# A change to a kernel

A Trainium2 kernel in raw Bass. Each change is traced through the code before it is run; then its result is given, and at the end why.

## The inputs

The reference program's inputs, by name, type and shape:

~~~text
x: float32 [625, 1024]
src: int32 [20625]
dst: int32 [20625]
edge_type_8: int32 [20625]
L0_gnn_weight: float32 [8, 1024, 1024]
L0_gnn_root: float32 [1024, 1024]
L0_gnn_bias: float32 [1024]
L0_gnn_w_gate: float32 [2048, 1024]
L0_gnn_b_gate: float32 [1024]
L0_ffn_weight_int8: int8 [1024, 1024]
L0_ffn_weight_scale: float32 [1024, 1]
L0_ffn_bias: float32 [1024]
L1_gnn_W: float32 [1024, 1024]
L1_gnn_b: float32 [1024]
L1_ffn_router_w: float32 [1024, 8]
L1_ffn_w1: float32 [8, 1024, 256]
L1_ffn_b1: float32 [8, 256]
L1_ffn_w2: float32 [8, 256, 1024]
L1_ffn_b2: float32 [8, 1024]
L1_ffn_sw1: float32 [1024, 256]
L1_ffn_sb1: float32 [256]
L1_ffn_sw2: float32 [256, 1024]
L1_ffn_sb2: float32 [1024]
~~~

## The kernel

This version passes the check below. Parts that the changes do not touch are left out, as marked.

~~~python
from contextlib import ExitStack
import numpy as np
import concourse.bass as bass
from concourse import mybir
F32 = mybir.dt.float32
F32R = mybir.dt.float32r
BF16 = mybir.dt.bfloat16
I32 = mybir.dt.int32
I8 = mybir.dt.int8
ALU = mybir.AluOpType
ACT = mybir.ActivationFunctionType
AX = mybir.AxisListType.X
N, D, R, E = 625, 1024, 8, 20625
P, C = 125, 5
NPAD = 626
HV = ((0, 314), (314, 312))
RI = R * N
TILES = 162
TG = 9
DUMMY = N * RI
ACCN = 128 * 24416
NACC = 2
CAP = 196
EPS = 1e-5
MAGIC = 12582912.0
RT = 10
SW = 2048
NHE = 3
NB = 8
KPACE = 4
ZPER = 4
class Queue:
    def __init__(self, sem):
        self.sem, self.n, self.items = sem, 0, []
    def __call__(self, fn, *waits, inc=True):
        self.items.append((waits, fn, (self.sem, 1) if inc else None))
        if inc:
            self.n += 1
        return (self.sem, self.n)
    def dma(self, sem, fn, *waits):
        self.items.append((waits, fn, (sem[0], 16)))
        sem[1] += 16
        return (sem[0], sem[1])
    def wait(self, *waits):
        self.items.append((waits, None, None))
    def emit(self, eng):
        seen = {}
# ... lines 48 to 56 left out
def gnn_ffn_kernel(nc, x, src, dst, typ, w_root, w_rel, w_gate, w_gnn, w_e1, w_e2, w_s1, w_s2, w_int8,
                   rbias, gbias, wscale, fbias, nbias, router, b1, b2, out):
    hd = nc.dram_tensor("h_scratch", (R, 2, P, C * 512), F32, kind="Internal").ap()
    xnd = nc.dram_tensor("xn_scratch", (P, C * D), F32, kind="Internal").ap()
    zxd = nc.dram_tensor("zx_scratch", (2, P, C * 512), F32, kind="Internal").ap()
    keyd = nc.dram_tensor("key_scratch", (TILES, 128), F32, kind="Internal").ap()
    accd = [nc.dram_tensor(f"adj_scratch{i}", (ACCN, 1), F32, kind="Internal").ap() for i in range(NACC)]
    x_v = x.rearrange("(c p) d -> p c d", p=P)
    out_v = out.rearrange("(c p) d -> p c d", p=P)
    with ExitStack() as ctx:
        def sb(name, shape, dt, where=ctx):
            return where.enter_context(nc.sbuf_tensor(name, shape, dt))
        def sem(name):
            return ctx.enter_context(nc.semaphore(name))
        def dsem(name):
            return [sem(name), 0]
        PE, DV, AC, PO, SP = (Queue(sem(f"done_{n}")) for n in ("pe", "dve", "act", "pool", "sp"))
        xTh = sb("xTh", [128, 8, NPAD], F32R)
        xTl = sb("xTl", [128, 8, NPAD], F32R)
        U = sb("U", [P, C, D], F32)
        stage = sb("stage", [128, 2, SW], F32)
        rh = sb("rh", [128, RT, 512], F32R)
        rl = sb("rl", [128, RT, 512], F32R)
        AT = sb("AT", [P, C, N], F32R)
        BA = sb("BA", [P, D], F32)
        BB = sb("BB", [P, D], F32)
        ident = sb("ident", [128, 128], F32)
        identb = sb("identb", [128, 128], BF16)
        onesf = sb("onesf", [128, 128], F32)
        ones2 = sb("ones2", [P, 2], F32R)
        st = sb("st", [P, C, 2, 6], F32)
        mv = sb("mv", [P, C, 2], F32)
        sm = sb("sm", [P, 8, C], F32)
        rc = sb("rc", [P, R, C], F32)
        epst = sb("epst", [P, 1], F32)
        deg = sb("deg", [P, 4, C], F32)
        zsc = sb("zsc", [P, 1], F32)
        qs = sb("qs", [P, 8], F32)
        triu = sb("triu", [128, 128], F32)
        wt8 = sb("wt8", [P, 8], F32)
        W8a = sb("W8a", [128, 4, D // 4], I32)
        ps = ctx.enter_context(nc.psum_tensor("ps", [128, NB, 512], F32))
        ph1 = ExitStack()
        He = sb("He", [P, NHE, 512], F32, ph1)
        crow = sb("crow", [1, N], F32, ph1)
# ... lines 102 to 104 left out
        Ar = sb("Ar", [P, 2, C, N], F32R, ph1)
        ph1.close()
        ph0 = ExitStack()
        sb("hole0", [P, NHE, 512], F32, ph0)
# ... lines 109 to 112 left out
        KR = sb("KR", [128, 2, TG * 128], F32, ph0)
        EQ = sb("EQ", [128, TG, 128], BF16, ph0)
# ... lines 115 to 121 left out
        Z = sb("Z", [128, 1526], F32, ph0)
        ph0.close()
        ph3 = ExitStack()
        uTh = sb("uTh", [128, 8, NPAD], F32R, ph3)
        uTl = sb("uTl", [128, 8, NPAD], F32R, ph3)
        sb("hole3", [P, 2 * C * D - 16 * NPAD], F32, ph3)
        X = sb("X", [P, C, D], F32, ph3)
        xch = sb("xch", [P, D], F32, ph3)
        ph3.close()
        ph4 = ExitStack()
        Wb = sb("Wb", [128, 8, D], BF16, ph4)
        xq = sb("xq", [P, C, D], BF16, ph4)
        xqT = sb("xqT", [128, 8, N], BF16, ph4)
        ph4.close()
        ph4 = ExitStack()
        sb("hole4", [128, 3 * C * D], F32, ph4)
        W8b = sb("W8b", [128, 4, D // 4], I32, ph4)
        ph4.close()
        ph5 = ExitStack()
        gh = sb("gh", [P, C, D], F32R, ph5)
        gl = sb("gl", [P, C, D], F32R, ph5)
        ph5.close()
        ph6 = ExitStack()
        hm = sb("hm", [128, 2, 2, NPAD], F32, ph6)
# ... lines 146 to 155 left out
        MK = sb("MK", [P, 2, C, 8], F32, ph6)
# ... lines 157 to 165 left out
        def bank():
            while turn[0] % NB in held:
                turn[0] += 1
            b = turn[0] % NB
            turn[0] += 1
            held.add(b)
            return b, readers[b]
        def free(b, *tokens):
            held.discard(b)
            readers[b] = tokens
        groups, tile_group = [], []
        s_ld = [dsem("s_ld0"), dsem("s_ld1")]
        loaded, nload = [], [0]
        used, nsplit, ntile, done_tiles = {}, [0], [0], [0]
        hi_done, lo_done = [], []
        def add_group(src_ap, n, rows, waits):
            for t in range(n):
                tile_group.append((len(groups), t))
            groups.append((src_ap, n, rows, waits))
        def load_group():
            g = nload[0]
            if g >= len(groups):
                return
            src_ap, n, rows, waits = groups[g]
            before = ()
            if g >= 2:
                last = max(i for i, (gg, _) in enumerate(tile_group) if gg == g - 2)
                before = (hi_done[last], lo_done[last])
            loaded.append(SP.dma(s_ld[g % 2], lambda e, g=g: e.dma_start(stage[0:rows, g % 2, 0:n * 512], src_ap),
                                 *before, *waits()))
            nload[0] += 1
            if g >= 3:
                zero_some(ZPER)
        def split_tile():
            i = nsplit[0]
            if i >= len(tile_group):
                return
            g, t = tile_group[i]
            rows, n = groups[g][2], groups[g][1]
            s = stage[0:rows, g % 2, t * 512:(t + 1) * 512]
            h, l = rh[0:rows, i % RT, :], rl[0:rows, i % RT, :]
            free_slot = (used[i - RT],) if i >= RT else ()
            a = AC(lambda e: e.copy(h, s), loaded[g], *free_slot)
            b = DV(lambda e: e.tensor_tensor(l, s, h.bitcast(F32), ALU.subtract), a)
            hi_done.append(a)
            lo_done.append(b)
            nsplit[0] += 1
            if t == n - 1:
                load_group()
        def split_ahead():
            while done_tiles[0] in used:
                done_tiles[0] += 1
            while nsplit[0] < min(done_tiles[0] + RT, len(tile_group)):
                split_tile()
        def next_tile():
            split_ahead()
            i = ntile[0]
            ntile[0] += 1
            return i, rh[:, i % RT, :], rl[:, i % RT, :], lo_done[i]
        no = lambda: ()
        h_stored = {}
        for q in range(4):
            add_group(w_root[q], 4, 128, no)
        for q in range(4 * R):
            add_group(w_rel[q], 4, 128, no)
        for hf in range(2):
# ... lines 232 to 237 left out
        for hf in range(2):
# ... lines 239 to 246 left out
        for n in range(9):
            if n < 8:
                add_group(w1_of(order[n + 1]), 4, 128, no)
            add_group(w2_of(order[n]), 4, 128, no)
        t_ones = PO(lambda e: e.memset(onesf[:], 1.0))
        t_z = PO(lambda e: e.memset(Z[:], 0.0))
        t_id = PO(lambda e: e.affine_select(out=ident[:], in_=onesf[:], pattern=[[-1, 128]], compare_op=ALU.is_equal,
                                            fill=0.0, base=0, channel_multiplier=1), t_ones)
        t_tri = PO(lambda e: e.affine_select(out=tri[:], in_=onesf[:], pattern=[[-1, 128]], compare_op=ALU.is_gt,
                                             fill=0.0, base=0, channel_multiplier=1), t_ones)
        t_dum = PO(lambda e: e.iota(dum[:], pattern=[[0, 1]], base=DUMMY, channel_multiplier=1,
                                    allow_small_or_imprecise_dtypes=True))
        t_triu = PO(lambda e: e.affine_select(out=triu[:], in_=onesf[:], pattern=[[1, 128]], compare_op=ALU.is_gt,
                                              fill=0.0, base=0, channel_multiplier=-1), t_ones)
        t_wt8 = PO(lambda e: e.iota(wt8[:], pattern=[[-1, 8]], base=8, channel_multiplier=0,
                                    allow_small_or_imprecise_dtypes=True))
        t_eps = DV(lambda e: e.memset(epst[:], EPS))
        t_o2 = DV(lambda e: e.tensor_copy(ones2[:], onesf[0:P, 0:2]), t_ones)
        t_idb = DV(lambda e: e.tensor_copy(identb[:], ident[:]), t_id)
        t_zsc = DV(lambda e: e.memset(zsc[:], 0.0))
        t_pad = [AC(lambda e, t=t: e.activation(t[:, :, N:NPAD], onesf[:, 0:8].unsqueeze(2), ACT.Copy, scale=0.0), t_ones)
                 for t in (xTh, xTl)]
        s_x = [dsem(f"s_x{c}") for c in range(C)]
        t_x = [SP.dma(s_x[c], lambda e, c=c: e.dma_start(U[:, c, :], x_v[:, c, :])) for c in range(C)]
        s_e = dsem("s_e")
        t_erz = [DV(lambda e, i=i: e.memset(er[i][:], 0)) for i in range(3)]
        s_key = dsem("s_key")
        for i, a in enumerate((src, dst, typ)):
            AC.dma(s_e, lambda e, i=i, a=a: e.dma_start(er[i][:, 0, :], a[0:10368].rearrange("(p q) -> p q", q=128)),
                   t_erz[i])
            AC.dma(s_e, lambda e, i=i, a=a: e.dma_start(er[i][0:80, 1, :], a[10368:20608].rearrange("(p q) -> p q", q=128)))
            t_e = AC.dma(s_e, lambda e, i=i, a=a: e.dma_start(er[i][80:81, 1, 0:17], a[20608:20625].rearrange("(p q) -> p q", q=17)))
        s_b = [dsem("s_ba"), dsem("s_bb")]
# ... lines 280 to 282 left out
        load_group()
        s_z = dsem("s_z")
        zeros = [(accd[i].rearrange("(p a b) o -> p a (b o)", p=128, a=16), a) for i in range(NACC) for a in range(16)]
        t_zero = (s_z[0], 16 * len(zeros))
        def zero_some(n):
            for v, a in zeros[:n]:
                SP.dma(s_z, lambda e, v=v, a=a: e.dma_start(v[:, a, :], Z[:]), t_z)
            del zeros[:n]
        class Norm:
            def __init__(self, source, dst, th, tl, after=()):
                self.source, self.dst, self.th, self.tl, self.after = source, dst, th, tl, after
                self.t_stat, self.t_norm, self.t_turn, self.t_pe = {}, {}, {}, {}
            def stats(self, c, hf, *ready):
                src = self.source[:, c, hf * 512:(hf + 1) * 512]
                self.t_stat[c, hf] = DV(lambda e: e.bn_stats(st[:, c, hf, :], src), *ready)
            def norm(self, c, *ready):
                t = DV(lambda e: e.bn_aggr(mv[:, c, :], st[:, c, :, :].rearrange("p a b -> p (a b)")),
                       self.t_stat[c, 0], self.t_stat[c, 1])
                var = mv[:, c, 1:2]
                s, y, a = (sm[:, i, c:c + 1] for i in range(3))
                t = AC(lambda e: e.activation(s, var, ACT.Sqrt, bias=epst[:, 0:1]), t, t_eps)
                t = DV(lambda e: e.reciprocal(y, s), t)
                t = DV(lambda e: e.scalar_tensor_tensor(out=a, in0=var, scalar=EPS, in1=y, op0=ALU.add, op1=ALU.mult), t)
                t = DV(lambda e: e.scalar_tensor_tensor(out=a, in0=a, scalar=-0.5, in1=y, op0=ALU.mult, op1=ALU.mult), t)
                t = DV(lambda e: e.scalar_tensor_tensor(out=sm[:, 3, c:c + 1], in0=a, scalar=1.5, in1=y, op0=ALU.add, op1=ALU.mult), t)
                self.t_norm[c] = DV(lambda e: e.tensor_scalar(self.dst[:, c, :], self.source[:, c, :], mv[:, c, 0:1],
                                                              sm[:, 3, c:c + 1], ALU.subtract, ALU.mult), t, *ready)
            def turn(self, c, *ready):
                self.t_turn[c], self.t_pe[c] = turn_chunk(self.dst, self.th, self.tl, c,
                                                          ready or (self.t_norm[c],), self.after)
        def turn_chunk(source, th, tl, c, ready, after=()):
            for q in range(2):
                b, w = bank()
                def go(e, q=q, b=b):
                    for j in range(4):
                        k = 4 * q + j
                        ins = e.transpose(ps[:, b, j * P:(j + 1) * P], source[:, c, k * 128:(k + 1) * 128], ident[0:P, 0:P])
                    return ins
                t = PE(go, *ready, *w, t_id)
                pv = ps[:, b, 0:4 * P].rearrange("p (k n) -> p k n", k=4)
                h = th[:, 4 * q:4 * q + 4, c * P:(c + 1) * P]
                l = tl[:, 4 * q:4 * q + 4, c * P:(c + 1) * P]
                a = AC(lambda e, h=h, pv=pv: e.copy(h, pv), t, *after)
                d = DV(lambda e, h=h, l=l, pv=pv: e.tensor_tensor(l, pv, h.bitcast(F32), ALU.subtract), a)
                free(b, a, d)
            return d, t
        def inv_sqrt(a, t):
            t = AC(lambda e: e.activation(a[:, 1, :], a[:, 0, :], ACT.Sqrt), t)
            t = DV(lambda e: e.reciprocal(a[:, 2, :], a[:, 1, :]), t)
            t = DV(lambda e: e.tensor_tensor(a[:, 1, :], a[:, 2, :], a[:, 2, :], ALU.mult), t)
            t = DV(lambda e: e.tensor_tensor(a[:, 1, :], a[:, 1, :], a[:, 0, :], ALU.mult), t)
            t = DV(lambda e: e.tensor_scalar(a[:, 1, :], a[:, 1, :], -0.5, 1.5, ALU.mult, ALU.add), t)
            return DV(lambda e: e.tensor_tensor(a[:, 3, :], a[:, 2, :], a[:, 1, :], ALU.mult), t)
        def accumulate(banks, K, first, last, stat, after=(), each=None, pace=None):
            done = {}
            tiles = {}
            def product(k, c, inc):
                if k not in tiles:
                    tiles[k] = next_tile()
                i, mh, ml, ready = tiles[k]
                b, w = banks[c]
                sh, sl, rows = stat(k, c)
                parts = [(sh, mh), (sh, ml)] + ([(sl, mh)] if sl is not None else [])
                def go(e):
                    for n, (a, m) in enumerate(parts):
                        ins = e.matmul(ps[0:P, b, :], a, m[0:rows, :], start=(first and k == 0 and n == 0),
                                       stop=(last and k == K - 1 and n == len(parts) - 1))
                    return ins
                pre = after(c) if callable(after) else after
                return PE(go, ready, *pre, *(w if first and k == 0 else ()), inc=inc)
            if each is None:
                for k in range(K):
                    for c in range(C):
                        done[c] = product(k, c, inc=(c == C - 1 or k == K - 1))
                    used[tiles[k][0]] = done[C - 1]
                    if pace:
                        pace(k)
            else:
                for c in range(C):
                    for k in range(K):
                        t = product(k, c, inc=(c == C - 1 or k == K - 1))
                        if c == C - 1:
                            used[tiles[k][0]] = t
                    done[c] = t
                    each(c, t)
            return [done[c] for c in range(C)]
        def x_stat(k, c):
            return xTh[:, k, c * P:(c + 1) * P], xTl[:, k, c * P:(c + 1) * P], 128
        s_xn = dsem("s_xn")
        n1 = Norm(U, U, xTh, xTl, tuple(t_pad))
        def n1_norm(c):
            for hf in range(2):
                n1.stats(c, hf, t_x[c])
            n1.norm(c)
        for c in range(3):
            n1_norm(c)
        n1.turn(0)
        n1.turn(1)
        def edge_keys():
            t_k0 = DV(lambda e: e.scalar_tensor_tensor(out=kr0[:], in0=er[0][:], scalar=float(RI), in1=er[1][:],
                                                       op0=ALU.mult, op1=ALU.add), t_e)
            t_k1 = DV(lambda e: e.scalar_tensor_tensor(out=kr1[:], in0=er[2][:], scalar=float(N), in1=kr0[:],
                                                       op0=ALU.mult, op1=ALU.add), t_k0)
            t_key = PO(lambda e: e.affine_select(out=kr1[:, 1, :], in_=kr1[:, 1, :], pattern=[[-1, 128]],
                                                 compare_op=ALU.is_ge, fill=float(DUMMY + 128), base=E - 10368 - 1,
                                                 channel_multiplier=-128), t_k1)
            t_keyd = PO.dma(s_key, lambda e: e.dma_start(keyd.rearrange("(g p) q -> p g q", g=2), kr1[:]), t_key, t_k1)
            b, w = bank()
            for g in range(2):
                t = PE(lambda e, g=g, b=b: e.transpose(ps[:, b, g * 81:(g + 1) * 81], kr1[:, g, :], ident[0:81, 0:81]),
                       t_key, t_id, *w)
            t_kc = DV(lambda e, b=b: e.tensor_copy(kc[:], ps[:, b, 0:TILES]), t)
            free(b, t_kc)
            return t_keyd, t_kc
# ... lines 397 to 401 left out
        def key_load(g):
            w = (kr_free[g - 2],) if g >= 2 else ()
            kr_loaded[g] = AC.dma(s_kr[g % 2], lambda e: e.dma_start(
                KR[:, g % 2, :], keyflat[g * TG * 128:(g + 1) * TG * 128].partition_broadcast(128)), keys[0], *w)
        acc_last = [None] * NACC
        def key_group(g):
# ... lines 408 to 420 left out
            for n in range(g * TG, (g + 1) * TG):
                k = n % NACC
                w = (acc_last[k],) if acc_last[k] else ()
                acc_last[k] = PO.dma(s_acc[k], lambda e, n=n, k=k: e.indirect_dma_start(
                    accd[k], bass.IndirectOffsetOnAxis(ap=idx[:, n:n + 1], axis=0), cnt[:, n:n + 1], None,
                    compute_op=ALU.add), t, t1, t_zero, *w)
        NG = TILES // TG
        keys = []
        def root_chunk(c, t):
            if c + 3 < C:
                n1_norm(c + 3)
            if c + 2 < C:
                n1.turn(c + 2)
            if c == 2:
                keys.extend(edge_keys())
                key_load(0)
                key_load(1)
        s_he = [dsem(f"s_he{i}") for i in range(NHE)]
        he = [0]
        he_free = [()] * NHE
        kg = [0]
        def key_pace(k):
            g = kg[0]
            if k % KPACE == 0 and g < NG:
                key_group(g)
                if g + 2 < NG:
                    key_load(g + 2)
                kg[0] += 1
        u_done = {}
# ... lines 450 to 484 left out
        def load_adj(r):
            t = (a_done[r - 1],) if r else ()
            for k in range(NACC):
                t = (PO.dma(s_ac, lambda e, k=k: e.dma_start(
                    acb[:].rearrange("p (c i) -> p c i", c=C),
                    accd[k][0:N * RI, :].rearrange("(c p f) o -> p c (f o)", c=C, p=P)[:, :, r * N:(r + 1) * N],
                    accum_op=ALU.add if k else ALU.bypass), acc_last[0], acc_last[1], *t),)
            acc_loaded[r] = t
        def sum_adj(r):
            w = (a_used[r - 2], tot_done[r - 2]) if r >= 2 else ()
            arv = Ar[:, r % 2, :, :].rearrange("p c i -> p (c i)")
            a_done[r] = DV(lambda e: e.tensor_copy(arv, acb[:]), *acc_loaded[r], *w)
            flat = Atot[:].rearrange("p c i -> p (c i)")
            arf = arv.bitcast(F32)
            if r == 0:
                tot_done[r] = PO(lambda e: e.tensor_copy(flat, arf), a_done[r])
            else:
                tot_done[r] = PO(lambda e: e.tensor_tensor(flat, flat, arf, ALU.add), a_done[r], tot_done[r - 1])
        def a_stat(r):
            return lambda k, c: (Ar[:, r % 2, k, c * P:(c + 1) * P], None, P)
        u_turn, u_pe = {}, {}
        def n_turn(c):
            u_turn[c], u_pe[c] = turn_chunk(U, uTh, uTl, c, (u_done[c, 0], u_done[c, 1]), u_over)
# ... lines 508 to 515 left out
        def turn_adjacency():
            t = tot_done[R - 1]
            for c in range(C):
                t = PO(lambda e, c=c: e.tensor_tensor(Atot[:, c, c * P:(c + 1) * P], Atot[:, c, c * P:(c + 1) * P],
                                                      ident[0:P, 0:P], ALU.add), t)
            t_self = t
            out = []
            for ic in range(C):
                (b, w), (b_, w_) = bank(), bank()
                def turn_adj(e, ic=ic, b=b, b_=b_):
                    for jc in range(C):
                        o = ps[0:P, b, jc * P:(jc + 1) * P] if jc < 4 else ps[0:P, b_, 0:P]
                        ins = e.transpose(o, Atot[:, jc, ic * P:(ic + 1) * P], ident[0:P, 0:P])
                    return ins
                t = PE(turn_adj, t_self, *w, *w_)
                t1 = AC(lambda e, ic=ic, b=b: e.copy(AT[:, ic, 0:4 * P], ps[0:P, b, 0:4 * P]), t)
                t2 = AC(lambda e, ic=ic, b=b_: e.copy(AT[:, ic, 4 * P:N], ps[0:P, b, 0:P]), t)
                free(b, t1)
                free(b_, t2)
                out += [t1, t2]
            d = DV(lambda e: e.tensor_reduce(deg[:, 0, :], Atot[:], AX, ALU.add), t_self)
            return out, inv_sqrt(deg, d), d
        load_adj(0)
        sum_adj(0)
        load_adj(1)
        u_over = ()
        for r in range(R):
            (b, w), (b_, w_) = bank(), bank()
            def counts(e, b=b, b_=b_, r=r):
                for o, (n0, nn) in ((b, (0, 314)), (b_, (313, 312))):
                    for j in range(C):
                        ins = e.matmul(ps[0:1, o, 0:nn], ones2[:, 0:1], Ar[:, r % 2, j, n0:n0 + nn], start=(j == 0), stop=(j == C - 1))
                return ins
            t = PE(counts, a_done[r], t_o2, *w, *w_)
            pre = (crow_read,) if r else ()
            t1 = DV(lambda e, b=b: e.tensor_scalar(crow[:, 0:314], ps[0:1, b, 0:314], 1.0, None, ALU.max), t, *pre)
            t2 = DV(lambda e, b=b_: e.tensor_scalar(crow[:, 314:N], ps[0:1, b, 1:312], 1.0, None, ALU.max), t)
# ... lines 553 to 555 left out
            def columns(e, b=rc_bank[0]):
                for c in range(C):
                    ins = e.matmul(ps[0:P, b, c:c + 1], crow[:, c * P:(c + 1) * P], onesf[0:1, 0:1], start=True, stop=True)
                return ins
            for hf in range(2):
# ... lines 561 to 567 left out
                elif r < R - 1:
                    done = accumulate(banks, C, True, True, a_stat(r), after=(a_done[r],))
                else:
                    done = accumulate(banks, C, True, True, a_stat(r), after=(a_done[r],), each=lambda c, t: u_chunk(c, t, banks))
                    a_used[r] = done[-1]
                    split_ahead()
                    break
                for c in range(C):
                    b = banks[c][0]
                    cols = slice(hf * 512, (hf + 1) * 512)
                    t = DV(lambda e, b=b, c=c, cols=cols, r=r: e.scalar_tensor_tensor(
                        out=U[:, c, cols], in0=ps[0:P, b, :], scalar=rc[:, r, c:c + 1], in1=U[:, c, cols],
                        op0=ALU.mult, op1=ALU.add), done[c], t_rc, u_done[c, hf])
                    u_done[c, hf] = t
                    free(b, t)
                if hf == 0 and r == R - 1:
                    t_AT, t_dinv, t_deg = turn_adjacency()
                    u_over = (*t_AT, t_deg, crow_read, a_used[R - 2], *[f for s in range(NHE) for f in he_free[s]])
                if hf == 1:
                    a_used[r] = done[-1]
                if hf == 0 and r + 1 < R:
                    sum_adj(r + 1)
                    if r + 2 < R:
                        load_adj(r + 2)
        x_free = (a_used[R - 1],)
        s_xr = dsem("s_xr")
        t_xr = SP.dma(s_xr, lambda e: e.dma_start(X[:].rearrange("p c d -> p (c d)"), xnd), t_xnd, *x_free)
        s_xc, s_zc = dsem("s_xc"), dsem("s_zc")
        t_prep, t_gap = {}, {}
        def prepare():
            lx = lz = x_free + (u_done[0, 0],)
            for c in range(C):
                a = AC(lambda e, c=c: e.activation(U[:, c, :], U[:, c, :], ACT.Tanh), u_pe[c])
                t_gap[c] = DV(lambda e, c=c: e.tensor_tensor(U[:, c, :], U[:, c, :], X[:, c, :], ALU.subtract), a, t_xr)
                l = SP.dma(s_xc, lambda e, c=c: e.dma_start(xch[:], x_v[:, c, :]), *lx)
                p = PO(lambda e, c=c: e.tensor_tensor(X[:, c, :], X[:, c, :], xch[:], ALU.add), l, t_gap[c])
                lx = (p,)
                for hf in range(2):
                    l = SP.dma(s_zc, lambda e, c=c, hf=hf: e.dma_start(
                        BA[:, hf * 512:(hf + 1) * 512], zxd[hf].rearrange("p (c n) -> p c n", c=C)[:, c, :]),
                        *lz, *h_stored[R, hf])
                p2 = PO(lambda e, c=c: e.tensor_tensor(BA[:], U[:, c, :], BA[:], ALU.mult), l, t_gap[c])
                t_prep[c] = PO(lambda e, c=c: e.tensor_tensor(X[:, c, :], X[:, c, :], BA[:], ALU.add), p, p2)
                lz = (t_prep[c],)
        def u_stat(k, c):
            return uTh[:, k, c * P:(c + 1) * P], uTl[:, k, c * P:(c + 1) * P], 128
        x1 = {}
        def z_out(hf, c, b, t):
            cols = slice(hf * 512, (hf + 1) * 512)
            t = DV(lambda e: e.tensor_tensor(U[:, c, cols], ps[0:P, b, :], U[:, c, cols], ALU.mult), t, t_prep[c])
            free(b, t)
            x1[c, hf] = DV(lambda e: e.tensor_tensor(X[:, c, cols], X[:, c, cols], U[:, c, cols], ALU.add), t, t_prep[c])
        n2 = Norm(X, U, None, None)
        banks = [bank() for _ in range(C)]
        def z0(c, t):
            if c == 0:
                n_turn(C - 1)
            if c == 2:
                prepare()
        done = accumulate(banks, 8, True, True, u_stat, after=lambda c: (u_turn[c],), each=z0)
        split_ahead()
        for c in range(C):
            z_out(0, c, banks[c][0], done[c])
        for c in range(C):
            n2.stats(c, 0, x1[c, 0])
        s_w8 = dsem("s_w8")
        SP.dma(s_w8, lambda e: e.dma_start(W8a[:].rearrange("p k n -> p (k n)"), w_int8[:, 0:1024]))
        t_w8 = SP.dma(s_w8, lambda e: e.dma_start(W8b[:].rearrange("p k n -> p (k n)"), w_int8[:, 1024:2048]), *t_prep.values())
        t_ws = SP.dma(s_b[0], lambda e: e.dma_start(BA[:], wscale.partition_broadcast(P)), *t_prep.values())
        t_fb = SP.dma(s_b[1], lambda e: e.dma_start(BB[:], fbias.partition_broadcast(P)), *t_prep.values())
        banks2 = [bank() for _ in range(C)]
        t_max, t_xf = {}, {}
        def z1(c, t):
            z_out(1, c, banks2[c][0], t)
            n2.stats(c, 1, x1[c, 1])
            n2.norm(c)
            t_max[c] = DV(lambda e: e.tensor_reduce(sm[:, 4, c:c + 1], U[:, c, :], AX, ALU.max, apply_absolute_value=True), n2.t_norm[c])
            t_xf[c] = PO(lambda e: e.tensor_tensor(X[:, c, :], X[:, c, :], BB[:], ALU.add), n2.t_norm[c], t_fb)
        done = accumulate(banks2, 8, True, True, u_stat, each=z1)
        z_end = done[-1]
        w8 = lambda k: (W8a if k < 4 else W8b)[:, k % 4, :].bitcast(I8)
        t = DV(lambda e: e.tensor_reduce(qs[:, 0:1], sm[:, 4, :], AX, ALU.max), *t_max.values())
        b, w = bank()
        t = PE(lambda e, b=b: e.transpose(ps[0:1, b, 0:P], qs[:, 0:1], ident[0:P, 0:P]), t, *w)
        t = DV(lambda e, b=b: e.tensor_reduce(qs[0:1, 1:2], ps[0:1, b, 0:P], AX, ALU.max), t)
        free(b, t)
        b, w = bank()
        t = PE(lambda e, b=b: e.matmul(ps[0:P, b, 0:1], onesf[0:1, 0:P], qs[0:1, 1:2], start=True, stop=True), t, *w)
        t_xs = DV(lambda e, b=b: e.tensor_scalar(qs[:, 2:3], ps[0:P, b, 0:1], 1.0 / 127.0, EPS, ALU.mult, ALU.max), t)
        free(b, t_xs)
        t = DV(lambda e: e.reciprocal(qs[:, 3:4], qs[:, 2:3]), t_xs)
        t_wb = [PO(lambda e, k=k: e.tensor_copy(Wb[:, k, :], w8(k)), t_w8, z_end) for k in (0, 1, 4, 5)]
        t_wb += [AC(lambda e, k=k: e.copy(Wb[:, k, :], w8(k)), t_w8, z_end) for k in (2, 3, 6, 7)]
        t_q = {}
        t_qT = {}
        def quantise(c):
            d = DV(lambda e: e.tensor_scalar(U[:, c, :], U[:, c, :], qs[:, 3:4], MAGIC, ALU.mult, ALU.add), t)
            t_q[c] = DV(lambda e: e.tensor_scalar(xq[:, c, :], U[:, c, :], -MAGIC, 127.0, ALU.add, ALU.min), d, z_end)
            b, w = bank()
            pb = ps[:, b, :].bitcast(BF16)
            def turn_q(e):
                for k in range(8):
                    ins = e.transpose(pb[:, k * 128:k * 128 + P], xq[:, c, k * 128:(k + 1) * 128], identb[0:P, 0:P])
                return ins
            m = PE(turn_q, t_q[c], t_idb, *w)
            src = pb.rearrange("p (k n) -> p k n", k=8)[:, :, 0:P]
            t_qT[c] = DV(lambda e: e.tensor_scalar(xqT[:, :, c * P:(c + 1) * P], src, -128.0, None, ALU.max), m)
            free(b, t_qT[c])
        n3 = Norm(X, U, xTh, xTl, (z_end,))
        x2 = {}
        for c in range(C):
            quantise(c)
        for c in range(C):
            t = []
            for hf in range(2):
                cols = slice(hf * 512, (hf + 1) * 512)
                b, w = bank()
                def ffn(e, c=c, b=b, cols=cols):
                    for k in range(8):
                        ins = e.matmul(ps[0:P, b, :], xqT[:, k, c * P:(c + 1) * P], Wb[:, k, cols], start=(k == 0), stop=(k == 7))
                    return ins
                ffn_end = PE(ffn, t_qT[c], *t_wb, *w)
                d = DV(lambda e, c=c, b=b, cols=cols: e.scalar_tensor_tensor(
                    out=U[:, c, cols], in0=ps[0:P, b, :], scalar=qs[:, 2:3], in1=BA[:, cols], op0=ALU.mult, op1=ALU.mult),
                    ffn_end, t_ws, t_q[c])
                free(b, d)
                t.append(d)
            for hf in range(2):
                cols = slice(hf * 512, (hf + 1) * 512)
                x2[c, hf] = DV(lambda e, c=c, cols=cols: e.tensor_tensor(X[:, c, cols], X[:, c, cols], U[:, c, cols], ALU.add),
                               t[hf], t_xf[c])
                n3.stats(c, hf, x2[c, hf])
            n3.norm(c)
            if c:
                n3.turn(c - 1)
        t_nb = SP.dma(s_b[0], lambda e: e.dma_start(BA[:], nbias.partition_broadcast(P)), d)
        g_done = {}
        def g_out(hf, c, b, t):
            cols = slice(hf * 512, (hf + 1) * 512)
            t = DV(lambda e: e.tensor_tensor(U[:, c, cols], ps[0:P, b, :], BA[:, cols], ALU.add), t, t_nb, n3.t_pe[c])
            free(b, t)
            a = AC(lambda e: e.activation(gh[:, c, cols], U[:, c, cols], ACT.Copy, scale=deg[:, 3, c:c + 1]),
                   t, t_dinv, ffn_end)
            g_done[c, hf] = DV(lambda e: e.scalar_tensor_tensor(
                out=gl[:, c, cols], in0=U[:, c, cols], scalar=deg[:, 3, c:c + 1], in1=gh[:, c, cols].bitcast(F32),
                op0=ALU.mult, op1=ALU.subtract), a, ffn_end)
        banks = [bank() for _ in range(C)]
        def g0(c, t):
            if c == 0:
                n3.turn(C - 1)
        done = accumulate(banks, 8, True, True, x_stat, after=lambda c: (n3.t_turn[c],), each=g0)
        split_ahead()
        for c in range(C):
            g_out(0, c, banks[c][0], done[c])
        banks3 = [bank() for _ in range(C)]
        accumulate(banks3, 8, True, True, x_stat, each=lambda c, t: g_out(1, c, banks3[c][0], t))
        split_ahead()
        s_sm = dsem("s_sm")
        n4 = Norm(X, U, xTh, xTl)
        x3 = {}
        for c in range(C):
            for hf in range(2):
                cols = slice(hf * 512, (hf + 1) * 512)
                b, w = bank()
                def spread(e, c=c, b=b, cols=cols, k0=0, k1=C):
                    for k in range(k0, k1):
                        for m in (gh, gl):
                            ins = e.matmul(ps[0:P, b, :], AT[:, k, c * P:(c + 1) * P], m[:, k, cols],
                                           start=(k == 0 and m is gh), stop=(k == C - 1 and m is gl))
                    return ins
                for k in range(C):
                    gnn_end = PE(lambda e, k=k, f=spread: f(e, k0=k, k1=k + 1), g_done[k, hf], *t_AT, *w, inc=(k == C - 1))
                x3[c, hf] = DV(lambda e, c=c, b=b, cols=cols: e.scalar_tensor_tensor(
                    out=X[:, c, cols], in0=ps[0:P, b, :], scalar=deg[:, 3, c:c + 1], in1=X[:, c, cols],
                    op0=ALU.mult, op1=ALU.add), gnn_end, t_dinv)
                free(b, x3[c, hf])
                n4.stats(c, hf, x3[c, hf])
            n4.norm(c, *[g_done[c, hf] for hf in range(2)])
            if c:
                n4.turn(c - 1)
        n4.turn(C - 1)
        t_xT = tuple(n4.t_turn.values())
        t_n = n4.t_norm
        SP.dma(s_sm, lambda e: e.dma_start(rw[:].rearrange("p k n -> p (k n)"), router), gnn_end)
        SP.dma(s_sm, lambda e: e.dma_start(b1s[:].rearrange("p k n -> p (k n)"), b1))
        t_sm = SP.dma(s_sm, lambda e: e.dma_start(b2s[:], b2))
        a = AC(lambda e: e.copy(rwh[:], rw[:]), t_sm)
        t_rw = DV(lambda e: e.tensor_tensor(rwl[:], rw[:], rwh[:].bitcast(F32), ALU.subtract), a)
        def router_logits():
            t_l = []
            for v0, vn in HV:
                b, w = bank()
                def route(e, b=b, v0=v0, vn=vn):
                    for k in range(8):
                        for n, (s, m) in enumerate(((rwh, xTh), (rwl, xTh), (rwh, xTl))):
                            ins = e.matmul(ps[0:8, b, 0:vn], s[:, k, :], m[:, k, v0:v0 + vn], start=(k == 0 and n == 0),
                                           stop=(k == 7 and n == 2))
                    return ins
# ... lines 766 to 770 left out
            def turn_logits(e):
                for c in range(C):
                    ins = e.transpose(ps[0:P, b, 8 * c:8 * c + 8], lgT[:, c * P:(c + 1) * P], ident[0:8, 0:8])
                return ins
# ... lines 775 to 839 left out
        t_g = DV(lambda e: e.tensor_tensor(ga[3][:], ga[2][:], col(2), ALU.mult), t)
        def first_max(values, mask, t):
            t = DV(lambda e: e.tensor_reduce(gs[:, 3, :], values, AX, ALU.max), t)
            t = DV(lambda e: e.tensor_tensor(ga[4][:], values, col(3), ALU.is_equal), t)
            t = DV(lambda e: e.tensor_tensor(ga[4][:], ga[4][:], wtb, ALU.mult), t, t_wt8)
            t = DV(lambda e: e.tensor_reduce(gs[:, 4, :], ga[4][:], AX, ALU.max), t)
            return DV(lambda e: e.tensor_tensor(mask, ga[4][:], col(4), ALU.is_equal), t)
# ... lines 847 to 852 left out
        def ranks(e, b=b):
            m = MK[:].rearrange("p a c n -> p (a c n)")
            e.matmul(ps[0:P, b, 0:80], triu[0:P, 0:P], m, start=True, stop=True)
            return e.matmul(ps[0:P, b, 80:160], onesf[0:P, 0:P], m, start=True, stop=True)
# ... lines 857 to 887 left out
        def turn_comb(e, b=b, b_=b_):
            for c in range(C):
                o = ps[0:9, b, c * P:(c + 1) * P] if c < 4 else ps[0:9, b_, 0:P]
                ins = e.transpose(o, comb[:, c, :], ident[0:P, 0:P])
            return ins
# ... lines 893 to 897 left out
        for hf in range(2):
# ... lines 899 to 911 left out
        for hf in range(2):
            for c in range(C):
                t = SP.dma(s_out, lambda e, c=c, hf=hf: e.dma_start(out_v[:, c, hf * 512:(hf + 1) * 512],
                                                                   X[:, c, hf * 512:(hf + 1) * 512]), y_done[c, hf])
        SP.wait(t)
        block = ctx.enter_context(nc.Block())
        @block.sync
        def _(eng):
            SP.emit(eng)
        @block.gpsimd
        def _(eng):
            PO.emit(eng)
        @block.scalar
        def _(eng):
            AC.emit(eng)
        @block.vector
        def _(eng):
            DV.emit(eng)
        @block.tensor
        def _(eng):
            PE.emit(eng)
def u_rb_done(u_done):
    return u_done[0, 0]
def _program(nc, arrays):
    args = {n: nc.dram_tensor(f"in_{n}", a.shape, mybir.dt.from_np(a.dtype), kind="ExternalInput").ap()
            for n, a in arrays.items()}
    out = nc.dram_tensor("out_0", (N, D), F32, kind="ExternalOutput").ap()
    gnn_ffn_kernel(nc, *args.values(), out)
def _layout(i):
    i = {k: np.asarray(v) for k, v in i.items()}
    def square(w):
        k = w.shape[0] // 512
        return w.reshape(k, 4, 128, 2, 512).transpose(3, 0, 2, 1, 4).reshape(2 * k, 128, 2048)
    def up(w):
        return w.reshape(-1, 8, 128, 256).transpose(0, 2, 1, 3).reshape(-1, 128, 2048)
    def down(w):
        return w.reshape(-1, 2, 128, 2, 512).transpose(0, 2, 3, 1, 4).reshape(-1, 128, 2048)
# ... lines 949 to 967 left out
def kernel(**inputs):
    import concourse.bacc as _bacc
    from concourse.bass_utils import run_bass_kernel_spmd as _run
    arrays = _layout(inputs)
    nc = _bacc.Bacc("TRN2", target_bir_lowering=False, num_devices=1)
    _program(nc, arrays)
    r = _run(nc, [{f"in_{n}": a for n, a in arrays.items()}], core_ids=[0])
    return r.results[0]["out_0"]
~~~

## The check

Each version is built for the chip and then run in the instruction-level simulator with its race detector on. The run must end, and the outputs must be finite and agree with the reference within bounds. A version can fail by a data race, a semaphore race, a deadlock, NaN or inf, wrong values, a read of memory that it has not written, or a refusal by the build. The simulator fills memory that was never written with NaN and refuses most reads of bytes that still belong to an earlier tile.

## Change 1, to the kernel above

~~~diff
--- before.py
+++ after.py
@@ -71,8 +71,13 @@
         def dsem(name):
             return [sem(name), 0]
         PE, DV, AC, PO, SP = (Queue(sem(f"done_{n}")) for n in ("pe", "dve", "act", "pool", "sp"))
+        phx = ExitStack()
+        ZX = sb("ZX", [P, C, D], F32, phx)
+        XS = sb("XS", [P, C, D], F32, phx)
+        phx.close()
         xTh = sb("xTh", [128, 8, NPAD], F32R)
         xTl = sb("xTl", [128, 8, NPAD], F32R)
+        sb("holex", [128, 2 * C * D - 16 * NPAD], F32)
         U = sb("U", [P, C, D], F32)
         stage = sb("stage", [128, 2, SW], F32)
         rh = sb("rh", [128, RT, 512], F32R)
@@ -89,6 +94,7 @@
         sm = sb("sm", [P, 8, C], F32)
         rc = sb("rc", [P, R, C], F32)
         epst = sb("epst", [P, 1], F32)
+        magt = sb("magt", [P, 1], F32)
         deg = sb("deg", [P, 4, C], F32)
         zsc = sb("zsc", [P, 1], F32)
         qs = sb("qs", [P, 8], F32)
@@ -126,7 +132,6 @@
         uTl = sb("uTl", [128, 8, NPAD], F32R, ph3)
         sb("hole3", [P, 2 * C * D - 16 * NPAD], F32, ph3)
         X = sb("X", [P, C, D], F32, ph3)
-        xch = sb("xch", [P, D], F32, ph3)
         ph3.close()
         ph4 = ExitStack()
         Wb = sb("Wb", [128, 8, D], BF16, ph4)
@@ -212,10 +217,10 @@
             nsplit[0] += 1
             if t == n - 1:
                 load_group()
-        def split_ahead():
+        def split_ahead(most=RT):
             while done_tiles[0] in used:
                 done_tiles[0] += 1
-            while nsplit[0] < min(done_tiles[0] + RT, len(tile_group)):
+            for _ in range(min(most, done_tiles[0] + RT - nsplit[0], len(tile_group) - nsplit[0])):
                 split_tile()
         def next_tile():
             split_ahead()
@@ -260,7 +265,8 @@
                                               fill=0.0, base=0, channel_multiplier=-1), t_ones)
         t_wt8 = PO(lambda e: e.iota(wt8[:], pattern=[[-1, 8]], base=8, channel_multiplier=0,
                                     allow_small_or_imprecise_dtypes=True))
-        t_eps = DV(lambda e: e.memset(epst[:], EPS))
+        DV(lambda e: e.memset(epst[:], EPS))
+        t_eps = DV(lambda e: e.memset(magt[:], MAGIC))
         t_o2 = DV(lambda e: e.tensor_copy(ones2[:], onesf[0:P, 0:2]), t_ones)
         t_idb = DV(lambda e: e.tensor_copy(identb[:], ident[:]), t_id)
         t_zsc = DV(lambda e: e.memset(zsc[:], 0.0))
@@ -295,18 +301,25 @@
             def stats(self, c, hf, *ready):
                 src = self.source[:, c, hf * 512:(hf + 1) * 512]
                 self.t_stat[c, hf] = DV(lambda e: e.bn_stats(st[:, c, hf, :], src), *ready)
-            def norm(self, c, *ready):
+            def begin(self, c):
                 t = DV(lambda e: e.bn_aggr(mv[:, c, :], st[:, c, :, :].rearrange("p a b -> p (a b)")),
                        self.t_stat[c, 0], self.t_stat[c, 1])
+                self.t_root = AC(lambda e: e.activation(sm[:, 0, c:c + 1], mv[:, c, 1:2], ACT.Sqrt, bias=epst[:, 0:1]), t, t_eps)
+            def finish(self, c, *ready, act=False):
                 var = mv[:, c, 1:2]
                 s, y, a = (sm[:, i, c:c + 1] for i in range(3))
-                t = AC(lambda e: e.activation(s, var, ACT.Sqrt, bias=epst[:, 0:1]), t, t_eps)
-                t = DV(lambda e: e.reciprocal(y, s), t)
+                t = DV(lambda e: e.reciprocal(y, s), self.t_root)
                 t = DV(lambda e: e.scalar_tensor_tensor(out=a, in0=var, scalar=EPS, in1=y, op0=ALU.add, op1=ALU.mult), t)
                 t = DV(lambda e: e.scalar_tensor_tensor(out=a, in0=a, scalar=-0.5, in1=y, op0=ALU.mult, op1=ALU.mult), t)
                 t = DV(lambda e: e.scalar_tensor_tensor(out=sm[:, 3, c:c + 1], in0=a, scalar=1.5, in1=y, op0=ALU.add, op1=ALU.mult), t)
-                self.t_norm[c] = DV(lambda e: e.tensor_scalar(self.dst[:, c, :], self.source[:, c, :], mv[:, c, 0:1],
-                                                              sm[:, 3, c:c + 1], ALU.subtract, ALU.mult), t, *ready)
+                if act:
+                    t = DV(lambda e: e.scalar_tensor_tensor(out=a, in0=mv[:, c, 0:1], scalar=-1.0, in1=sm[:, 3, c:c + 1],
+                                                            op0=ALU.mult, op1=ALU.mult), t)
+                    self.t_norm[c] = AC(lambda e: e.activation(self.dst[:, c, :], self.source[:, c, :], ACT.Identity, bias=a,
+                                                               scale=sm[:, 3, c:c + 1]), t, *ready)
+                else:
+                    self.t_norm[c] = DV(lambda e: e.tensor_scalar(self.dst[:, c, :], self.source[:, c, :], mv[:, c, 0:1],
+                                                                  sm[:, 3, c:c + 1], ALU.subtract, ALU.mult), t, *ready)
             def turn(self, c, *ready):
                 self.t_turn[c], self.t_pe[c] = turn_chunk(self.dst, self.th, self.tl, c,
                                                           ready or (self.t_norm[c],), self.after)
@@ -373,10 +386,14 @@
         def n1_norm(c):
             for hf in range(2):
                 n1.stats(c, hf, t_x[c])
-            n1.norm(c)
-        for c in range(3):
-            n1_norm(c)
+            n1.begin(c)
+        n1_norm(0)
+        n1_norm(1)
+        n1.finish(0)
+        n1_norm(2)
+        n1.finish(1)
         n1.turn(0)
+        n1.finish(2)
         n1.turn(1)
         def edge_keys():
             t_k0 = DV(lambda e: e.scalar_tensor_tensor(out=kr0[:], in0=er[0][:], scalar=float(RI), in1=er[1][:],
@@ -431,6 +448,8 @@
                 n1_norm(c + 3)
             if c + 2 < C:
                 n1.turn(c + 2)
+            if c + 3 < C:
+                n1.finish(c + 3)
             if c == 2:
                 keys.extend(edge_keys())
                 key_load(0)
@@ -535,6 +554,20 @@
                 out += [t1, t2]
             d = DV(lambda e: e.tensor_reduce(deg[:, 0, :], Atot[:], AX, ALU.add), t_self)
             return out, inv_sqrt(deg, d), d
+        s_zc, s_xc, s_xl = dsem("s_zc"), dsem("s_xc"), dsem("s_xl")
+        t_parts = []
+        def gate_parts(r):
+            if r == 1:
+                for hf in range(2):
+                    t_zx = SP.dma(s_zc, lambda e, hf=hf: e.dma_start(
+                        ZX[:, :, hf * 512:(hf + 1) * 512], zxd[hf].rearrange("p (c n) -> p c n", c=C)), p1_end, *h_stored[R, hf])
+                t_parts.append(t_zx)
+            if r == 2:
+                t = SP.dma(s_xc, lambda e: e.dma_start(XS[:], x_v), p1_end)
+                for c in range(C):
+                    t = PO.dma(s_xl, lambda e, c=c: e.dma_start(XS[:, c, :], xnd[:, c * D:(c + 1) * D], accum_op=ALU.add), t, t_xnd)
+                t_parts.append(t)
+        p1_end = done[-1]
         load_adj(0)
         sum_adj(0)
         load_adj(1)
@@ -580,6 +613,8 @@
                         op0=ALU.mult, op1=ALU.add), done[c], t_rc, u_done[c, hf])
                     u_done[c, hf] = t
                     free(b, t)
+                if hf == 0:
+                    gate_parts(r)
                 if hf == 0 and r == R - 1:
                     t_AT, t_dinv, t_deg = turn_adjacency()
                     u_over = (*t_AT, t_deg, crow_read, a_used[R - 2], *[f for s in range(NHE) for f in he_free[s]])
@@ -592,31 +627,27 @@
         x_free = (a_used[R - 1],)
         s_xr = dsem("s_xr")
         t_xr = SP.dma(s_xr, lambda e: e.dma_start(X[:].rearrange("p c d -> p (c d)"), xnd), t_xnd, *x_free)
-        s_xc, s_zc = dsem("s_xc"), dsem("s_zc")
         t_prep, t_gap = {}, {}
         def prepare():
-            lx = lz = x_free + (u_done[0, 0],)
             for c in range(C):
                 a = AC(lambda e, c=c: e.activation(U[:, c, :], U[:, c, :], ACT.Tanh), u_pe[c])
                 t_gap[c] = DV(lambda e, c=c: e.tensor_tensor(U[:, c, :], U[:, c, :], X[:, c, :], ALU.subtract), a, t_xr)
-                l = SP.dma(s_xc, lambda e, c=c: e.dma_start(xch[:], x_v[:, c, :]), *lx)
-                p = PO(lambda e, c=c: e.tensor_tensor(X[:, c, :], X[:, c, :], xch[:], ALU.add), l, t_gap[c])
-                lx = (p,)
-                for hf in range(2):
-                    l = SP.dma(s_zc, lambda e, c=c, hf=hf: e.dma_start(
-                        BA[:, hf * 512:(hf + 1) * 512], zxd[hf].rearrange("p (c n) -> p c n", c=C)[:, c, :]),
-                        *lz, *h_stored[R, hf])
-                p2 = PO(lambda e, c=c: e.tensor_tensor(BA[:], U[:, c, :], BA[:], ALU.mult), l, t_gap[c])
-                t_prep[c] = PO(lambda e, c=c: e.tensor_tensor(X[:, c, :], X[:, c, :], BA[:], ALU.add), p, p2)
-                lz = (t_prep[c],)
+                o = slice(512, D)
+                p = PO(lambda e, c=c: e.tensor_tensor(ZX[:, c, o], ZX[:, c, o], U[:, c, o], ALU.mult), t_gap[c], *t_parts)
+                t_prep[c] = PO(lambda e, c=c: e.tensor_tensor(XS[:, c, o], XS[:, c, o], ZX[:, c, o], ALU.add), p)
         def u_stat(k, c):
             return uTh[:, k, c * P:(c + 1) * P], uTl[:, k, c * P:(c + 1) * P], 128
         x1 = {}
         def z_out(hf, c, b, t):
             cols = slice(hf * 512, (hf + 1) * 512)
-            t = DV(lambda e: e.tensor_tensor(U[:, c, cols], ps[0:P, b, :], U[:, c, cols], ALU.mult), t, t_prep[c])
-            free(b, t)
-            x1[c, hf] = DV(lambda e: e.tensor_tensor(X[:, c, cols], X[:, c, cols], U[:, c, cols], ALU.add), t, t_prep[c])
+            if hf == 0:
+                t = DV(lambda e: e.tensor_tensor(ZX[:, c, cols], ps[0:P, b, :], ZX[:, c, cols], ALU.add), t, *t_parts)
+                free(b, t)
+                t = DV(lambda e: e.tensor_tensor(U[:, c, cols], ZX[:, c, cols], U[:, c, cols], ALU.mult), t, t_gap[c])
+            else:
+                t = DV(lambda e: e.tensor_tensor(U[:, c, cols], ps[0:P, b, :], U[:, c, cols], ALU.mult), t, t_prep[c])
+                free(b, t)
+            x1[c, hf] = DV(lambda e: e.tensor_tensor(X[:, c, cols], XS[:, c, cols], U[:, c, cols], ALU.add), t, t_prep[c])
         n2 = Norm(X, U, None, None)
         banks = [bank() for _ in range(C)]
         def z0(c, t):
@@ -632,18 +663,23 @@
             n2.stats(c, 0, x1[c, 0])
         s_w8 = dsem("s_w8")
         SP.dma(s_w8, lambda e: e.dma_start(W8a[:].rearrange("p k n -> p (k n)"), w_int8[:, 0:1024]))
-        t_w8 = SP.dma(s_w8, lambda e: e.dma_start(W8b[:].rearrange("p k n -> p (k n)"), w_int8[:, 1024:2048]), *t_prep.values())
-        t_ws = SP.dma(s_b[0], lambda e: e.dma_start(BA[:], wscale.partition_broadcast(P)), *t_prep.values())
-        t_fb = SP.dma(s_b[1], lambda e: e.dma_start(BB[:], fbias.partition_broadcast(P)), *t_prep.values())
+        t_w8 = SP.dma(s_w8, lambda e: e.dma_start(W8b[:].rearrange("p k n -> p (k n)"), w_int8[:, 1024:2048]), *x_free)
+        t_ws = SP.dma(s_b[0], lambda e: e.dma_start(BA[:], wscale.partition_broadcast(P)), u_done[0, 0])
+        t_fb = SP.dma(s_b[1], lambda e: e.dma_start(BB[:], fbias.partition_broadcast(P)), u_done[0, 0])
         banks2 = [bank() for _ in range(C)]
         t_max, t_xf = {}, {}
         def z1(c, t):
             z_out(1, c, banks2[c][0], t)
             n2.stats(c, 1, x1[c, 1])
-            n2.norm(c)
+            n2.begin(c)
+            if c:
+                absmax(c - 1)
+            n2.finish(c, act=c < C - 1)
+        def absmax(c):
             t_max[c] = DV(lambda e: e.tensor_reduce(sm[:, 4, c:c + 1], U[:, c, :], AX, ALU.max, apply_absolute_value=True), n2.t_norm[c])
             t_xf[c] = PO(lambda e: e.tensor_tensor(X[:, c, :], X[:, c, :], BB[:], ALU.add), n2.t_norm[c], t_fb)
         done = accumulate(banks2, 8, True, True, u_stat, each=z1)
+        absmax(C - 1)
         z_end = done[-1]
         w8 = lambda k: (W8a if k < 4 else W8b)[:, k % 4, :].bitcast(I8)
         t = DV(lambda e: e.tensor_reduce(qs[:, 0:1], sm[:, 4, :], AX, ALU.max), *t_max.values())
@@ -656,13 +692,14 @@
         t_xs = DV(lambda e, b=b: e.tensor_scalar(qs[:, 2:3], ps[0:P, b, 0:1], 1.0 / 127.0, EPS, ALU.mult, ALU.max), t)
         free(b, t_xs)
         t = DV(lambda e: e.reciprocal(qs[:, 3:4], qs[:, 2:3]), t_xs)
-        t_wb = [PO(lambda e, k=k: e.tensor_copy(Wb[:, k, :], w8(k)), t_w8, z_end) for k in (0, 1, 4, 5)]
-        t_wb += [AC(lambda e, k=k: e.copy(Wb[:, k, :], w8(k)), t_w8, z_end) for k in (2, 3, 6, 7)]
+        t_wb = [PO(lambda e, k=k: e.tensor_copy(Wb[:, k, :], w8(k)), t_w8, z_end) for k in (0, 1)]
+        t_wb += [AC(lambda e, k=k: e.copy(Wb[:, k, :], w8(k)), t_w8, z_end) for k in range(2, 8)]
         t_q = {}
         t_qT = {}
+        for c in range(C):
+            t_q[c] = AC(lambda e, c=c: e.activation(U[:, c, :], U[:, c, :], ACT.Identity, bias=magt[:, 0:1], scale=qs[:, 3:4]), t, t_max[c])
         def quantise(c):
-            d = DV(lambda e: e.tensor_scalar(U[:, c, :], U[:, c, :], qs[:, 3:4], MAGIC, ALU.mult, ALU.add), t)
-            t_q[c] = DV(lambda e: e.tensor_scalar(xq[:, c, :], U[:, c, :], -MAGIC, 127.0, ALU.add, ALU.min), d, z_end)
+            t_q[c] = DV(lambda e: e.tensor_scalar(xq[:, c, :], U[:, c, :], -MAGIC, 127.0, ALU.add, ALU.min), t_q[c], z_end)
             b, w = bank()
             pb = ps[:, b, :].bitcast(BF16)
             def turn_q(e):
@@ -673,11 +710,15 @@
             src = pb.rearrange("p (k n) -> p k n", k=8)[:, :, 0:P]
             t_qT[c] = DV(lambda e: e.tensor_scalar(xqT[:, :, c * P:(c + 1) * P], src, -128.0, None, ALU.max), m)
             free(b, t_qT[c])
-        n3 = Norm(X, U, xTh, xTl, (z_end,))
+        n3 = Norm(X, U, xTh, xTl, (x1[C - 1, 1],))
         x2 = {}
+        quantise(0)
+        quantise(1)
         for c in range(C):
-            quantise(c)
-        for c in range(C):
+            if c + 2 < C:
+                quantise(c + 2)
+            if c:
+                split_ahead(2)
             t = []
             for hf in range(2):
                 cols = slice(hf * 512, (hf + 1) * 512)
@@ -697,9 +738,10 @@
                 x2[c, hf] = DV(lambda e, c=c, cols=cols: e.tensor_tensor(X[:, c, cols], X[:, c, cols], U[:, c, cols], ALU.add),
                                t[hf], t_xf[c])
                 n3.stats(c, hf, x2[c, hf])
-            n3.norm(c)
+            n3.begin(c)
             if c:
                 n3.turn(c - 1)
+            n3.finish(c, act=c < C - 1)
         t_nb = SP.dma(s_b[0], lambda e: e.dma_start(BA[:], nbias.partition_broadcast(P)), d)
         g_done = {}
         def g_out(hf, c, b, t):
@@ -721,7 +763,6 @@
             g_out(0, c, banks[c][0], done[c])
         banks3 = [bank() for _ in range(C)]
         accumulate(banks3, 8, True, True, x_stat, each=lambda c, t: g_out(1, c, banks3[c][0], t))
-        split_ahead()
         s_sm = dsem("s_sm")
         n4 = Norm(X, U, xTh, xTl)
         x3 = {}
@@ -742,9 +783,12 @@
                     op0=ALU.mult, op1=ALU.add), gnn_end, t_dinv)
                 free(b, x3[c, hf])
                 n4.stats(c, hf, x3[c, hf])
-            n4.norm(c, *[g_done[c, hf] for hf in range(2)])
+            n4.begin(c)
             if c:
                 n4.turn(c - 1)
+            if c > 1:
+                split_ahead(3)
+            n4.finish(c, *[g_done[c, hf] for hf in range(2)], act=c < C - 1)
         n4.turn(C - 1)
         t_xT = tuple(n4.t_turn.values())
         t_n = n4.t_norm
~~~

### Trace

1. Hunks in order.
- `ZX`, `XS` (`[P, C, D]` F32) are allocated in `phx` and released; `xTh`, `xTl`, `holex` then cover the same bytes.
- `magt` is added, `xch` removed.
- `split_ahead(most=RT)` gets a cap.
- `t_eps` becomes the token of the `magt` memset.
- `norm` splits into `begin` and `finish`, with one `self.t_root` per Norm and a ScalarE form (`act`).
- The n1 calls are reordered at the start and in `root_chunk`.
- `gate_parts` adds DMAs into `ZX` (`s_zc`) and `XS` (`s_xc`, `s_xl`) after `p1_end`.
- `prepare` and `z_out` use `ZX`, `XS`.
- `t_w8`, `t_ws`, `t_fb` get earlier waits.
- `z1` gains `absmax`.
- The `Wb` copies are redistributed; the first quantise step moves to ScalarE.
- `n3.after` becomes `x1[C-1, 1]`; the ffn loop is interleaved.
- One `split_ahead()` is removed; the n4 loop gains `split_ahead(3)`.

2. Space and overlap. `ZX` takes bytes 0 to 20480 of the region and `XS` 20480 to 40960. `xTh` takes 8·626·4 = 20032, `xTl` ends at 40064, and `holex` adds (10240 − 10016)·4 = 896, ending at 40960. Persistent growth is 896 plus `magt`. Phase 3 shrinks by 4096. The phase 0, 1 and 6 allocations are partly left out, so no total can be formed.

3. Is `self.t_root` the right token at each `finish`? The start runs `n1_norm(0)`, `n1_norm(1)`, `finish(0)`: `t_root` is chunk 1's Sqrt. It is a later count of the ScalarE semaphore, and the Trainium skill (PSUM — Partial Sum Buffer) states that the ScalarE and VectorE queues are strict FIFO, so it covers chunk 0's Sqrt. After `n1_norm(2)`, `finish(1)` and `finish(2)` both wait on chunk 2's. In `root_chunk` c=0: `n1_norm(3)`, `turn(2)` (finished already), `finish(3)`. c=1: norm 4, turn 3, finish 4. c=2: turn 4. Each Sqrt waits on VectorE work queued before the `finish`, so no cycle forms. `t_eps` is the count after both memsets and covers `epst`.

4. Do the DMAs into `ZX` and `XS` follow the last readers of `xTh`/`xTl`? They wait on `p1_end = done[-1]`, which is set in lines 450 to 484, left out. As printed it is a TensorE token from before the r loop. The printed r loop uses `a_stat` and touches neither tensor. `h_stored[R, hf]` and `t_xnd` order the DRAM sources. Both `ZX` DMAs share `s_zc`; `t_parts` holds the count 32, which needs both.

5. The `XS` chain. The SP load waits on `p1_end`; each accumulate DMA waits on `t`, the previous DMA: `s_xc` 16, then `s_xl` 16, 32, 48, 64, and the final token is 80. Accumulation is issued from GpSimd, which the Trainium skill (DMA: Bandwidth & Descriptors) requires. Shapes are `[P, D]` on both sides. The Pool queue blocks on these waits, but SP issues its load after only earlier-queued work, so the chain drains.

6. Values. Old: x1 = xn + x + gap·zx + ps·gap. New half 0: `ZX = ps + ZX`, `U = ZX·gap`, `X = XS + U`. New half 1: `XS += ZX·gap` on Pool, `U = ps·gap`, `X = XS + U`. Both agree. Pool touches columns 512 to 1024 of `ZX`, `XS`, `U`; `z_out(0)` touches 0 to 512. The write of `X[:, c]` follows `t_gap[c]`, its reader, through `t_prep[c]`. The `act` form gives x·rstd − mean·rstd. The ScalarE quantise step is one fused multiply-add with MAGIC; it can differ only near rounding ties.

7. The earlier `W8b` load. `W8b` sits at offset 3·C·D·4 = 61440 for 4096 bytes, directly after `X` (40960 to 61440), where `xch` was. The old `xch` load waited on `x_free` and `u_done[0, 0]`; the new load waits on `x_free` only. SP earlier waited on `t_xr`'s `a_used[R-1]`, a TensorE token later than `turn_adjacency`'s transposes and than matmuls waiting on `a_done[7]`. Which phase 1 tensor lies there is left out. If it is `Atot`, the `deg` reduce on VectorE is a reader; `split_ahead` calls between `t_xr` and `t_w8` reach `load_group`, whose `lo_done` waits are later VectorE counts. This closes on that route.

8. `BA`, `BB`. `u_done[0, 0]` here is the r=7 update of `U`, the same token the old first `BA` load used through `lz`. `BB` formerly waited on `t_prep`; its earlier readers are VectorE or left out, and lie before the r loop as far as printed. `prepare` no longer uses `BA`.

9. n2 with `act`. ScalarE writes `U[:, c, :]` after `t`, a VectorE token later than `x1[c, 1]`, the last VectorE reader of `U[:, c]`; the Pool reader `p` is covered by `t_prep[c]` before that. `absmax(c-1)` waits on `t_norm[c-1]`, and so does Pool's `X += BB`, which must follow ScalarE's read of `X`. `sm` rows 2 and 3 per column were last used by n1 on VectorE. Closed by the tokens.

10. n3 turns overwrite `ZX`/`XS` bytes. The ScalarE copy waits on `x1[4, 1]`, the last VectorE reader of `XS`, which itself waited on `t_prep[4]`, the last Pool access. The ffn loop: quantise 0, 1, then c+2 at c=0, 1, 2; `t_qT[c]` exists before `ffn`. The closure variable `t` is no longer read in `quantise`. The VectorE write of `U` waits on `t_q[c]`, now the VectorE token. `begin(c)`, `turn(c-1)`, `finish(c)` keep `t_root` at chunk c.

11. Who writes the pad column? `t_pad` writes `xTh[:, :, 625:626]` and `xTl[:, :, 625:626]` once, at the start. `turn_chunk` writes `th[:, 4q:4q+4, c*P:(c+1)*P]`, columns 0 to 624 only. After `gate_parts`, the pad bytes have been rewritten under the names `ZX` and `XS`: xTh k=0 pad is float 625 of `ZX`, and xTl k=7 pad is float 5008 + 7·626 + 625 = 10015, inside `XS`. The diff adds no second pad write.

12. Is the pad read? `route` reads `m[:, k, v0:v0 + vn]` with `HV = ((0, 314), (314, 312))`; the second range is 314 to 626 and includes column 625 of `xTh` at k=0, n=0. On partitions 0 to 124 those bytes were last written through `ZX`. The simulator refuses most reads of bytes that still belong to another tile. The printed lines of `router_logits` show no rewrite before the matmul; the left-out part comes after `route`. The data there is finite, so the fault is the refused read and not NaN.

13. Remaining. `split_ahead(2)` and `(3)` split only tiles with `i − RT < done_tiles`, so `used[i − RT]` exists; `next_tile` still tops up fully. n4's ScalarE `finish` waits on `g_done` before writing `U`.

14. Weighing. The orderings traced close, with step 7 resting partly on unseen layout and step 2 leaving a small chance of a space refusal. The stale pad read in `route` occurs on every schedule, so the forecast is a refused read of `xTh` column 625.

Verdict before the run: it reads memory that it has not written, or goes out of bounds (chance of passing: 10 in 100).

### Result

The version read memory that it had not written, or went out of bounds.

~~~text
RuntimeError: Attempt to read data for sbuf tensor xTh (id: 8) accessed memory that's potentially conflicting with
  - ZX (line 68, 
~~~

## Trying a fix

Steps 11 and 12 found it. In the message, the tensor read, `xTh` (id 8), fits column 625 in `route`; the conflicting owner is `ZX` (line 68, where the text is cut). A second zero write, after `x1[C - 1, 1]`, must restore both pads, since `XS` overlays `xTl`'s.

~~~diff
--- before.py
+++ after.py
@@ -711,5 +711,7 @@
             t_qT[c] = DV(lambda e: e.tensor_scalar(xqT[:, :, c * P:(c + 1) * P], src, -128.0, None, ALU.max), m)
             free(b, t_qT[c])
-        n3 = Norm(X, U, xTh, xTl, (x1[C - 1, 1],))
+        t_pad = [AC(lambda e, t=t: e.activation(t[:, :, N:NPAD], onesf[:, 0:8].unsqueeze(2), ACT.Copy, scale=0.0), t_ones, x1[C - 1, 1])
+                 for t in (xTh, xTl)]
+        n3 = Norm(X, U, xTh, xTl, (x1[C - 1, 1], *t_pad))
         x2 = {}
         quantise(0)
~~~

The pads are zeroed under their own names after the last use of `ZX` and `XS`, and the n3 and n4 turn copies follow on the ScalarE queue, so `route` is ordered behind them through `n4.t_turn`. No space is added, and `x1[C - 1, 1]` is queued before anything that waits on these writes. The remaining risk is a second fault that the refused read hid, such as the early `W8b` load of step 7, or a use in the left-out lines. Chance of passing: 85 in 100.

The patched version passed the check.

The run confirms that the two repeated pad writes end the refused read, and that no second fault shows in the check; the patched version was not run on a chip. The patch cures the fault and keeps the whole change. Its `t_ones` wait adds nothing, since ScalarE already waited for it at the first pad write. The xTl half was not tested alone. That the refused read was `route`'s rests on the trace, as the message names no instruction.

## Why change 1 failed

The rule comes from the check and the message: most reads of bytes last written under another tensor's name are refused. `route` also stands in the kernel before the change, where no other tensor shared the pad bytes, so the single `t_pad` write at the start held for the whole kernel.

On a chip, that column feeds only its own output column of `route`, and `turn_logits` reads columns 0 to 624. Harm through the left-out expert code is unsettled (not run).

The trace in hindsight. Steps 11 and 12 decided it: one pad write before `gate_parts`, and a read range that ends at column 625. The sums 20032, 40064, 896, 61440 and 10015 recount correctly.

Steps 4, 7 and 8 rested on left-out lines (the source of `done[-1]`, the phase 1 layout under `W8b`, the earlier readers of `BB`). The patched version was built and passed with those lines unchanged, so the space doubt of step 2 is closed and the race detector accepted those waits. That settles nothing about the chip. Step 12's "The data there is finite" was not tested, and its naming of `route` as the reader is likely but not confirmed by the message.

To carry over. When a change lays a temporary tensor over a long-lived one, list every byte that the temporary's writes touch and that later reads of the old name cover, pad columns included. Check that each is written again under the old name after the temporary's last use of it and before the read.
